# A change to a kernel

A Trainium2 kernel in raw Bass. Each change is traced through the code before it is run; then its result is given, and at the end why.

## The inputs

From the reference program:

~~~python
kernel_name = 'mk_decoder_preln_d2_seqx_r8_1dfb91'
~~~

The reference program's inputs, by name, type and shape:

~~~text
x: float32 [8, 128, 128]
ctx_1024: float32 [8, 128, 128]
mask_Bx1xSxS2_ik1: int32 [8, 1, 128, 128]
L0_attn_W_in: float32 [128, 128]
L0_attn_W_val: float32 [128, 128]
L0_attn_W_q: float32 [128, 128]
L0_attn_W_mix: float32 [4, 128]
L0_attn_W_rout: float32 [128, 128]
L0_attn_W_up: float32 [128, 128]
L0_attn_W_gate: float32 [128, 128]
L0_attn_W_down: float32 [128, 128]
L0_attn_logit_decay: float32 [4, 32]
L0_attn_initial_state: float32 [4, 32]
L0_xattn_Wq: float32 [128, 128]
L0_xattn_bq: float32 [128]
L0_xattn_Wk: float32 [128, 128]
L0_xattn_bk: float32 [128]
L0_xattn_Wv: float32 [128, 128]
L0_xattn_bv: float32 [128]
L0_xattn_Wo: float32 [128, 128]
L0_xattn_bo: float32 [128]
L0_ffn_router_w: float32 [16, 128]
L0_ffn_bias: float32 [16]
L0_ffn_gate_w: float32 [16, 128, 128]
L0_ffn_up_w: float32 [16, 128, 128]
L0_ffn_down_w: float32 [16, 128, 128]
L0_ffn_sh_gate_w: float32 [128, 256]
L0_ffn_sh_up_w: float32 [128, 256]
L0_ffn_sh_down_w: float32 [256, 128]
L1_attn_lt_w_in: float32 [384, 128]
L1_attn_lt_b_in: float32 [384]
L1_attn_lt_w_out: float32 [128, 128]
L1_attn_lt_b_out: float32 [128]
L1_attn_st_w_in: float32 [384, 128]
L1_attn_st_b_in: float32 [384]
L1_attn_st_w_out: float32 [128, 128]
L1_attn_st_b_out: float32 [128]
L1_attn_protos: float32 [8, 128]
L1_attn_fus_w: float32 [128, 256]
L1_attn_fus_b: float32 [128]
L1_ffn_centroids: float32 [8, 128]
L1_ffn_W1: float32 [8, 128, 512]
L1_ffn_b1: float32 [8, 512]
L1_ffn_W2: float32 [8, 512, 128]
L1_ffn_b2: float32 [8, 128]
~~~

## The kernel

This version passes the check below. Parts that the changes do not touch are left out, as marked.

~~~python
from contextlib import ExitStack
import concourse.bass as bass
from concourse import mybir
F32 = mybir.dt.float32
F16 = mybir.dt.float16
BF16 = mybir.dt.bfloat16
I32 = mybir.dt.int32
ALU = mybir.AluOpType
ACT = mybir.ActivationFunctionType
X = mybir.AxisListType.X
B, S, D = 8, 128, 128
H, HD = 16, 8
# ... lines 13 to 21 left out
E0, E0ALL = 16, 18
E1, FC1 = 8, 4
HALF = 4
DEPTH = 3
SEGS = 8
PAD = 8
# ... lines 28 to 33 left out
def program(nc, A, out):
    ctx = ExitStack()
    with ctx:
# ... lines 37 to 66 left out
        r_w = sb("r_w", [128, E0 + E1])
        r_bias = sb("r_bias", [128, E0])
# ... lines 69 to 112 left out
        sg = sb("sg", [128, B, E0])
        sg_b = sb("sg_b", [128, B, E0])
# ... lines 115 to 121 left out
        ranked = sb("ranked", [128, B, E0 + PAD])
        left = sb("left", [128, B, E0 + PAD])
        top8 = sb("top8", [128, B, 8])
        picked = sb("picked", [128, B, E0])
        wsum = sb("wsum", [128, B])
        comb = sb("comb", [128, E0ALL, B])
# ... lines 128 to 146 left out
        bk4, bk5, bk6, bk7 = (pb(f"bk{n}", 512) for n in (4, 5, 6, 7))
        bk7h = bk7[:, :].bitcast(F16)
        bank_a, bank_b = sc[0][:, 0:512], sc[0][:, 512:1024]
        bank_c, bank_d = sc[1][:, 0:512], sc[1][:, 512:1024]
        GATE = (bank_a, bank_b, bk6[:, :])
        UP = (bank_c, bank_d, bk7[:, :])
        AV, SUMS = bk6[:, 0:128], bk6[:, 128:256]
# ... lines 154 to 161 left out
        ln_stats, ln_step, xn_done, xnT_ps, xnT_sb, x_done, x_end = (
            sem(n) for n in ("ln_stats", "ln_step", "xn_done", "xnT_ps", "xnT_sb", "x_done", "x_end"))
        (a_mix_ps, a_mix, a_mixT, a_sub, a_exp, a_proj, a_sig, a_silu, a_upd, a_scan, a_upg, a_qs, a_rs, a_read,
         a_out) = (
            sem("a_" + n) for n in ("mix_ps", "mix", "mixT", "sub", "exp", "proj", "sig", "silu", "upd", "scan",
                                    "upg", "qs", "rs", "read", "out"))
        qk_ps, v_ps, rope_m, rope_rd, qkv_sb, v_sb = (
            sem(n) for n in ("qk_ps", "v_ps", "rope_m", "rope_rd", "qkv_sb", "v_sb"))
# ... lines 170 to 180 left out
        x_hi, x_lo = sem("x_hi"), sem("x_lo")
        c_whi, c_wlo, c_gu, c_silu, c_act, c_ghi, c_glo, c_y, c_acc = (
            sem("c_" + n) for n in ("whi", "wlo", "gu", "silu", "act", "ghi", "glo", "y", "acc"))
        f_whi, f_wlo, f_h, f_gelu, f_hi_d, f_hi_a, f_lo, f_y, f_acc = (
            sem("f_" + n) for n in ("whi", "wlo", "h", "gelu", "hi_d", "hi_a", "lo", "y", "acc"))
        XN_B, XN_C, XN_D, XN_F = 8, 16, 24, 40
        XT_B, XT_C, XT_D, XT_F = 2, 6, 8, 12
        LN_B, LN_C, LN_D, LN_F = 2, 6, 8, 16
        X_HI = {LN_C: 0, LN_F: 2}
        XN_OF = {LN_C: XN_C, LN_F: XN_F}
        XT_OF = {LN_C: XT_C, LN_F: XT_F}
        ROUTED = {LN_C: 0, LN_F: 2}
# ... lines 193 to 212 left out
        def rows_of(p):
            return bk6[:, 256:512] if p.kind == "long" and p.i == 0 else bk5[:, 0:256]
# ... lines 215 to 220 left out
        def attention_b(stage):
            n = B // 2
            for t in range(n + 2):
                stage(cross(t) if t < n else None, cross(t - 1) if 0 <= t - 1 < n else None,
                      cross(t - 2) if t >= 2 else None, nxt=cross(t + 1) if t + 1 < n else None,
                      ahead=LN_C if t == n else None, last=LN_C if t == n + 1 else None)
        def attention_de(stage):
# ... lines 228 to 231 left out
            for t in range(count + 2):
                r, p, q, done = at(t), at(t - 1), at(t - 2), at(t - 3)
                nxt = at(t + 1)
                stage(r, p, q, nxt=nxt if nxt and nxt.kind != "segment" else None,
                      late=done if done and done.kind == "segment" else None,
                      ahead=LN_F if t == count else None, last=LN_F if t == count + 1 else None)
# ... lines 238 to 290 left out
        def _(pool):
# ... lines 292 to 305 left out
            pool.memset(ranked[:, :, E0:], SENTINEL)
            pool.memset(ranked1[:, :, E1:], SENTINEL)
            pool.memset(comb[:, 0:E0ALL - E0, :], 1.0)
# ... lines 309 to 343 left out
            def split_high(p, s):
# ... lines 345 to 352 left out
                elif p.kind == "given":
                    pool.wait_ge(ld_ctx[p.i % 2], 16 * (p.i // 2) + 16)
                    pool.wait_ge(xn_done, XN_D + 2 * p.norm + s + 1)
# ... lines 356 to 372 left out
                qq, kk, _ = parts(r, s)
                qs = q_all[:, s, :].rearrange("p (h c) -> p h c", c=SLOT)
                ks = k_all[:, s, :].rearrange("p (h c) -> p h c", c=SLOT)
                pool.wait_ge(u_hi, r.n + s + 1)
                pool.tensor_tensor(qs[:, :, 16:24], heads(qq), qs[:, :, 0:8], ALU.subtract)
                pool.tensor_tensor(ks[:, :, 8:16], heads(kk), ks[:, :, 0:8], ALU.subtract).then_inc(u_lo, 1)
            def stage(r, p, q, nxt=None, late=None, ahead=None, last=None):
                if p:
                    copy_values(p, 0)
                if r:
                    if r.kind == "segment":
                        segment_rows(r)
                    split_high(r, 0)
                    split_low(r, 0)
                if p:
                    copy_values(p, 1)
                if ahead:
                    rsqrt(ahead, 4, at=4)
                if nxt:
                    at = slot_of(nxt)
                    rsqrt((LN_B if nxt.kind == "cross" else LN_D) + nxt.norm, 2, at=at)
                    if nxt.kind == "given":
                        pool.wait_ge(e_any, 3 * nxt.i + 3)
                        pool.tensor_tensor(rstd_any[:, at:at + 2], rstd[:, at:at + 2], mask_any[:, :, 1], ALU.mult)\
                            .then_inc(e_q, 1)
                if r:
                    split_high(r, 1)
                    split_low(r, 1)
                if r and r.kind == "cross" and r.i:
                    weights_low(r.i - 1, r.i - 1)
                if r and r.kind == "given" and r.i >= 2:
                    weights1_low(r.i - 2, r.i - 2)
            rsqrt(LN_B, 2)
            attention_b(stage)
            def gated_low(n, k):
                pool.wait_ge(c_ghi, n + 1)
# ... lines 409 to 414 stand in the diff
                gated_low(k, k)
            with pool.Fori(1, E0ALL // DEPTH - 1) as p:
                for k in range(2 * DEPTH):
                    if k % 2 == 0:
                        weights_low(DEPTH * p + k // 2 + 1, (k // 2 + 1) % DEPTH)
                    gated_low(2 * DEPTH * p + k, k)
            for k in range(2 * DEPTH):
                if k < 2:
                    weights_low(E0ALL - 2 + k, k + 1)
                gated_low(2 * E0ALL - 2 * DEPTH + k, k)
            rsqrt(LN_D, 2)
            attention_de(stage)
            rsqrt(LN_F + 1, 4)
            weights1_low(2, 0)
            with pool.Fori(1, E1 // 2 - 1) as p:
                for k in range(2):
                    weights1_low(2 * p + k + 1, (k + 1) % 2)
            weights1_low(E1 - 1, 1)
        @block.scalar
        def _(act):
            def evac_xT(dst, src, count):
                act.wait_ge(xnT_ps, count)
                act.activation(dst, src, ACT.Copy).then_inc(xnT_sb, 1)
            def evac_parts(ffn, h):
                t, bank = slice(h * 512, (h + 1) * 512), (bk5, bk6)[h][:, :]
                evac_xT(xnT_all[:, t], bank, XT_OF[ffn] + h + 1)
                act.activation(xT_hi[:, t], bank, ACT.Copy).then_inc(x_hi, 1)
            evac_xT(xnT_all[:, 0:512], bk4[:, :], 1)
            evac_xT(xnT_all[:, 512:1024], bk5[:, :], 2)
            act.wait_ge(a_sub, 1)
            act.activation(mix_e[:, :, :], mix_e[:, :, :], ACT.Exp).then_inc(a_exp, 1)
            act.wait_ge(ld_wa, 32)
            act.activation(decay[:, :], decay_in[:, 0:1], ACT.Sigmoid)
            for h in range(2):
                act.wait_ge(a_proj, h + 1)
                act.activation(wg[:, h * 512:(h + 1) * 512], (bank_a, bank_b)[h], ACT.Sigmoid).then_inc(a_sig, 1)
            for k, (dst, banks) in enumerate(((cand, (bank_c, bank_d)), (local_gate, (bk4[:, :], bk5[:, :])))):
# ... lines 452 to 458 left out
            def weights_high(e, count, slot):
                act.wait_ge(ld_w0[slot], 16 * count)
                if not (isinstance(e, int) and e < DEPTH):
                    act.wait_ge(c_y, 2 * e - 4 if not isinstance(e, int) else
                                1 + max(n for n in range(2 * E0ALL) if place(n)[0] == e - DEPTH))
                act.activation(w0_hi[:, slot, :], w0[:, slot, :], ACT.Copy).then_inc(c_whi, 1)
# ... lines 465 to 472 left out
            def values_in(r, s):
# ... lines 474 to 476 left out
                act.activation(qkv[:, s, 2 * D:], bk6[:, 384:512], ACT.Copy).then_inc(v_sb, 1)
            def inputs(r, s):
                act.wait_ge(u_vpad, r.n - 1 + s)
                act.wait_ge(qk_ps, r.n + s + 1)
                act.activation(qkv[:, s, :], bk5[:, 0:384], ACT.Copy).then_inc(qkv_sb, 1)
# ... lines 482 to 488 left out
            def stage(r, p, q, nxt=None, late=None, ahead=None, last=None):
# ... lines 490 to 506 left out
                    stacks_m(p.n, 0)
                    exp(p.n, 1)
                    exp(p.n, 0)
                if r:
                    if r.kind == "cross" and p:
                        values_in(r, 1)
                    stacks(r.n, 0)
                    if r.kind == "cross" and not p:
                        values_in(r, 1)
                    if r.kind in ("long", "segment"):
                        inputs(r, 1)
                if q and q.kind == "segment":
                    act.wait_ge(d_short_ps, q.i + 1)
                    act.activation(longT[:, :, :].rearrange("p s t -> p (s t)"), bk4[:, 0:256], ACT.Identity,
                                   bias=lt_bo[:, 0:1]).then_inc(d_long, 1)
                if p:
                    stacks_m(p.n + 1, 1)
                if r and r.kind == "cross" and r.i:
                    weights_high(r.i - 1, 1, r.i - 1)
                if r and r.kind == "given" and r.i >= 2:
                    weights1_high(r.i - 2, 1, r.i - 2)
                if ahead:
                    evac_parts(ahead, 0)
                if last:
                    router_exp(last, 0)
            def router_exp(ffn, h):
                some = sg[:, HALF * h:HALF * (h + 1), 0:{LN_C: E0, LN_F: E1}[ffn]]
                act.wait_ge(r_low, ROUTED[ffn] + h + 1)
                act.activation(some, some, ACT.Exp, scale=-1.0).then_inc(r_exp, 1)
            attention_b(stage)
            def silu(n, k):
                act.wait_ge(c_gu, n + 1)
                act.activation(silu_h[:, k % DEPTH, :], GATE[k % DEPTH], ACT.Silu).then_inc(c_silu, 1)
            def gated_high(n, k):
                act.wait_ge(c_act, n + 1)
                act.activation(gated_hi[:, k % DEPTH, :], gated[:, k % DEPTH, :], ACT.Copy).then_inc(c_ghi, 1)
# ... lines 543 to 557 stand in the diff
                    silu(2 * DEPTH * p + k, k)
                    if k % 2 == 0:
                        weights_high(DEPTH * p + k // 2 + 1, p + 1 + (k // 2 + 1) // DEPTH, (k // 2 + 1) % DEPTH)
                    gated_high(2 * DEPTH * p + k, k)
            for k in range(2 * DEPTH):
                silu(2 * E0ALL - 2 * DEPTH + k, k)
                if k < 2:
                    weights_high(E0ALL - 2 + k, E0ALL // DEPTH, k + 1)
                gated_high(2 * E0ALL - 2 * DEPTH + k, k)
            attention_de(stage)
            def gelu(n, k):
                for fc in range(FC1):
                    act.wait_ge(f_h, 4 * n + fc + 1)
                    act.activation(hid[:, k % 2, fc, :], (bank_a, bank_b, bank_c, bank_d)[fc], ACT.Gelu,
                                   bias=w1[:, k // 2, 1024 + fc:1025 + fc]).then_inc(f_gelu, 1)
            def hidden_high(n, k):
                for fc in range(2, FC1):
                    act.wait_ge(f_gelu, 4 * n + fc + 1)
                    act.activation(hid_hi[:, k % 2, fc, :], hid[:, k % 2, fc, :], ACT.Copy).then_inc(f_hi_a, 1)
            for k in range(4):
                if k == 3:
                    weights1_high(2, 2, 0)
                gelu(k, k)
                hidden_high(k, k)
                if k == 0:
                    evac_parts(LN_F, 1)
                    router_exp(LN_F, 1)
                if k == 2:
                    for h in range(2):
                        act.wait_ge(gT_ps, h + 1)
                        act.activation(gatesT[:, h * 512:(h + 1) * 512], (bk6, bk7)[h][0:E1, :], ACT.Copy)\
                           .then_inc(gT_sb, 1)
            with act.Fori(1, E1 // 2 - 1) as p:
                for k in range(4):
                    if k % 2 == 1:
                        weights1_high(2 * p + k // 2 + 1, p + 1 + k // 2, (k // 2 + 1) % 2)
# ... lines 594 to 601 left out
        def _(pe):
            def transposes(dst, first, count, at=0):
                for k in range(count):
                    pe.wait_ge(xn_done, first + k + 1)
# ... lines 606 to 611 left out
            transposes(bk5[:, :], 4, 4, at=4)
            pe.wait_ge(ld_wa, 32)
            W = {name: wa[:, k * D:(k + 1) * D] for k, name in
                 enumerate(("in", "val", "gate", "q", "up", "rout", "down"))}
            pe.wait_ge(xnT_sb, 2)
            for b in range(B):
                mm = pe.matmul(bk6[:, NS * b:NS * b + NS], xnT_all[:, b * S:(b + 1) * S], wa[:, 7 * D:],
# ... lines 619 to 623 left out
            for k, (bank, name) in enumerate(((bank_a, "in"), (bank_b, "in"), (bank_c, "val"), (bank_d, "val"),
                                              (bk4[:, :], "gate"), (bk5[:, :], "gate"))):
                project(bank, name, k % 2)
            pe.wait_ge(a_mix, 1)
            for b in range(B):
                mm = pe.transpose((bk6, bk7)[b // HALF][:, b % HALF * 128:b % HALF * 128 + 128],
                                  mix_rep[:, b, :], ident[:, :])
            mm.then_inc(a_mixT, 1)
            for h in range(2):
# ... lines 633 to 635 left out
                project((bank_c, bank_d)[h], "up", h)
# ... lines 637 to 719 left out
            def read_out(h):
# ... lines 721 to 723 left out
                for b in range(HALF):
# ... lines 725 to 727 left out
                    mm = pe.matmul(dst, local_gate[:, t], W["down"], start=False, stop=True)
                mm.then_inc(a_out, 1)
            def keep_busy(bank, count):
                for _ in range(count):
                    pe.matmul(bank.rearrange("p (g q) -> p g q", g=G), ident_h[:, :],
                              ident_h[:, :].unsqueeze(1).to_broadcast([128, G, S]), start=True, stop=True)
            def normed(r):
                if r.kind == "cross":
                    if r.i:
                        pe.wait_ge(rope_rd, r.n)
                    transposes(bk5[:, 0:256], XN_B + r.n, 2)
# ... lines 739 to 742 left out
            def inputs(r, s, q):
                if r.kind == "cross":
# ... lines 745 to 749 left out
                    add_bias(bk5[:, :], B_QK, 512)
                    out_q = bk5[:, :].rearrange("p (a b c) -> p a b c", a=2, b=2)
# ... lines 752 to 760 left out
                    add_bias(bk6[:, 384:512], B_V, 128)
                    pe.matmul(bk6[:, 384:512], context, wb[:, 4 * D:5 * D], start=False, stop=True,
                              skip_group_check=True).then_inc(v_ps, 1)
                elif r.kind in ("long", "segment"):
# ... lines 765 to 768 left out
                    elif r.i == 0:
                        pe.wait_ge(c_acc, 2 * E0ALL)
                    add_bias(bk5[:, 0:384], bias, 384)
                    pe.matmul(bk5[:, 0:384], xnT[:, s * S:(s + 1) * S], wd[:, at * D:(at + 3) * D],
# ... lines 773 to 834 left out
            def logits(ffn, h):
                bank, weights, width = (bk4, bk5)[h], *{LN_C: (r_w[:, 0:E0], E0), LN_F: (r_w[:, E0:], E1)}[ffn]
                pe.wait_ge(xnT_sb, XT_OF[ffn] + h + 1)
                if h == 0:
                    if ffn == LN_C:
                        pe.wait_ge(x_done, 1 + B // 2)
                    else:
                        pe.wait_ge(x_end, B // 2 - 1)
                for k in range(HALF):
                    b = HALF * h + k
                    mm = pe.matmul(bank[:, width * k:width * (k + 1)], xnT_all[:, b * S:(b + 1) * S], weights,
                                   start=True, stop=True)
                mm.then_inc(r_ps, 1)
            def gate_up(e, n, k):
                slot, h = k // 2 % DEPTH, k % 2
                if isinstance(n, int):
                    e, h = place(n)
                    slot = e % DEPTH
                if h == 0:
                    pe.wait_ge(c_wlo, e + 1)
                t = slice(h * 512, (h + 1) * 512)
                for bank, c in ((GATE[k % DEPTH], slice(0, 128)), (UP[k % DEPTH], slice(128, 256))):
                    pe.matmul(bank, w0_hi[:, slot, c], xT_hi[:, t], start=True, stop=False)
                    pe.matmul(bank, w0_lo[:, slot, c], xT_hi[:, t], start=False, stop=False)
                    mm = pe.matmul(bank, w0_hi[:, slot, c], xT_lo[:, t], start=False, stop=True)
                mm.then_inc(c_gu, 1)
            def hidden(e, n, k, chunks=range(FC1)):
                slot, h = k // 2, k % 2
                if h == 0:
                    pe.wait_ge(f_wlo, e + 1)
                t = slice(h * 512, (h + 1) * 512)
                for fc in chunks:
                    if not (isinstance(n, int) and n == 0):
                        pe.wait_ge(f_gelu, 4 * n - 3 + fc)
                    bank, c = (bank_a, bank_b, bank_c, bank_d)[fc], slice(fc * 128, (fc + 1) * 128)
                    pe.matmul(bank, w1_hi[:, slot, c], xT_hi[:, t], start=True, stop=False)
                    pe.matmul(bank, w1_lo[:, slot, c], xT_hi[:, t], start=False, stop=False)
                    pe.matmul(bank, w1_hi[:, slot, c], xT_lo[:, t], start=False, stop=True).then_inc(f_h, 1)
# ... lines 873 to 878 stand in the diff
                    stack_T(p, 1)
                if r and r.kind == "long" and not p:
                    keep_busy(bank_d, 7)
                if r and r.kind in ("cross", "long"):
                    normed(r)
                if r and not p:
                    keep_busy(bank_d, 2)
                if late:
                    late_transposes(late)
                if q:
# ... lines 889 to 894 stand in the diff
                    inputs(r, 0, q)
                    if r.kind == "segment":
                        segments(r)
                if q:
                    numerators(q.n + 1, 1, r)
                if p:
                    stack_maxima(p, 0, True)
                if q:
                    sums(q.n + 1, 1)
                if late:
                    late_fusion(late)
# ... lines 906 to 911 stand in the diff
                if r and r.kind == "long" and not p:
                    keep_busy(bank_d, 10)
                if r:
                    stack_T(r, 0)
                if p:
                    scores_T(p, 0, 0, True)
                    scores(p, 1, 1)
                if r:
                    inputs(r, 1, q)
                if last:
                    pe.wait_ge(x_lo, X_HI[last] + 1)
                    if last == LN_C:
                        gate_up(0, 0, 0)
                    else:
                        hidden(0, 0, 0, range(2))
                    pe.wait_ge(r_low, ROUTED[last] + 1)
                if q and q.kind == "segment":
                    late_projections(q, r)
                elif q and q.kind != "long":
                    outputs(q)
                if p:
                    numerators(p.n, 0, r)
                    stack_maxima(p, 1, r)
                    sums(p.n, 0)
                if ahead:
                    transposes(bk5[:, :], XN_OF[ahead], 4, at=4)
            read_out(0)
            pe.wait_ge(ready, 4)
            pe.wait_ge(made, 2)
            pe.wait_ge(ld_wb, 7 * 16)
            pe.wait_ge(a_silu, 4)
            keep_busy(bk5[:, :], 18)
            attention_b(stage)
            def down(n, k):
                slot = place(n)[0] % DEPTH if isinstance(n, int) else k // 2 % DEPTH
                pe.wait_ge(c_ghi, n + 1)
                pe.wait_ge(c_glo, n + 1)
                shared = isinstance(n, int) and n < 4
                bank = (bk4, bk5)[place(n)[1] if shared else k % 2]
                if shared and n == 2:
                    pe.wait_ge(r_low, ROUTED[LN_C] + 2)
                if not shared:
                    pe.wait_ge(c_acc, 2 if isinstance(n, int) and n == 4 else n - 1)
                for b in range(HALF):
                    t = slice(b * 128, (b + 1) * 128)
                    first = place(n)[0] == 0 and b == 0 if shared else True
                    dst, g_hi, g_lo = bank[:, t], gated_hi[:, k % DEPTH, t], gated_lo[:, k % DEPTH, t]
                    pe.matmul(dst, g_hi, w0_hi[:, slot, 256:384], start=first, stop=False, skip_group_check=shared)
                    pe.matmul(dst, g_hi, w0_lo[:, slot, 256:384], start=False, stop=False, skip_group_check=shared)
# ... lines 961 to 973 stand in the diff
                for k in range(2 * DEPTH):
                    down(2 * DEPTH * p + k, k)
                    gate_up(DEPTH * p + (k + 3) // 2, 2 * DEPTH * p + k + 3, (k + 3) % (2 * DEPTH))
            last = 2 * E0ALL - 2 * DEPTH
            for k in range(2 * DEPTH):
                down(last + k, k)
                if k < DEPTH:
                    gate_up((last + k + 3) // 2, last + k + 3, k + 3)
            attention_de(stage)
            def mixed(n, k, first):
                slot, h = k // 2, k % 2
                pe.wait_ge(f_hi_d, 2 * n + 2)
                pe.wait_ge(f_hi_a, 2 * n + 2)
                if not first:
                    pe.wait_ge(f_acc, n - 1)
                for b in range(HALF):
                    t = slice(b * 128, (b + 1) * 128)
                    dst = (bk4, bk5)[h][:, t]
                    for fc in range(FC1):
                        c = slice(512 + fc * 128, 512 + (fc + 1) * 128)
                        pe.matmul(dst, hid_hi[:, h, fc, t], w1_hi[:, slot, c], start=b == 0 and fc == 0, stop=False,
                                  skip_group_check=True)
                        pe.matmul(dst, hid_hi[:, h, fc, t], w1_lo[:, slot, c], start=False, stop=False,
                                  skip_group_check=True)
                for fp in range(2):
                    pe.wait_ge(f_lo, 2 * n + fp + 1)
                    for b in range(HALF):
                        t = slice(b * 128, (b + 1) * 128)
                        for fc in (2 * fp, 2 * fp + 1):
                            c = slice(512 + fc * 128, 512 + (fc + 1) * 128)
                            mm = pe.matmul((bk4, bk5)[h][:, t], hid_lo[:, h, fc, t], w1_hi[:, slot, c], start=False,
# ... lines 1005 to 1011 stand in the diff
            for k in range(4):
                hidden((k + 1) // 2, k + 1, (k + 1) % 4)
                mixed(k, k, k < 2)
                if k == 1:
                    pe.wait_ge(r_gates, 2)
                    for b in range(B):
                        mm = pe.transpose((bk6, bk7)[b // HALF][0:E1, b % HALF * 128:b % HALF * 128 + 128],
                                          gates1[:, b, :], ident[:, :])
                        if b % HALF == HALF - 1:
                            mm.then_inc(gT_ps, 1)
                    for h in range(2):
                        pe.wait_ge(gT_sb, h + 1)
                        for b in range(HALF):
                            t = h * 512 + b * 128
                            mm = pe.matmul((bk6, bk7)[h][:, b * 128:(b + 1) * 128], gatesT[:, t:t + 128], b2_sb[:, :],
                                           start=True, stop=True)
                        mm.then_inc(b2_ps, 1)
            with pe.Fori(1, E1 // 2 - 1) as p:
                for k in range(4):
                    hidden(2 * p + (k + 1) // 2, 4 * p + k + 1, (k + 1) % 4)
                    mixed(4 * p + k, k, False)
            last = 2 * E1 - 4
            for k in range(4):
                if k < 3:
                    hidden(E1 - 2 + (k + 1) // 2, last + k + 1, k + 1)
                mixed(last + k, k, False)
        @block.vector
        def _(dve):
            def norm_stats(first, count, group, at=0, early=0):
                dve.sem_inc(wait_held, 1)
                for k in range(early, count):
                    op = dve.bn_stats(stats[:, at + k, :], seq(first + k))
                op.then_inc(ln_stats, 1)
                dve.wait_ge(ln_stats, 2 * group + 1)
                dve.sem_inc(wait_held, 1)
                for k in range(count):
# ... lines 1048 to 1053 left out
            def norm_apply(first, count, group, at=0, scale=rstd):
                dve.wait_ge(ln_step, LN_STEPS * group + LN_STEPS)
                for k in range(count):
                    dve.tensor_scalar(xn[:, at + k, :], seq(first + k), mv[:, at + k, 0:1],
                                      scale[:, at + k:at + k + 1], ALU.subtract, ALU.mult).then_inc(xn_done, 1)
# ... lines 1059 to 1061 left out
            norm_apply(0, 4, 0)
            norm_apply(4, 4, 1, at=4)
            mix = bk6[:, 0:B * NS].rearrange("p (b n) -> p b n", b=B)
# ... lines 1065 to 1099 left out
            def read(h):
# ... lines 1101 to 1105 left out
                dve.tensor_tensor(local_gate[:, t], (bank_c, bank_d)[h], local_gate[:, t], ALU.mult).then_inc(a_upg, 1)
# ... lines 1107 to 1110 left out
                dve.tensor_tensor(states[:, t], (bk6, bk7)[h][:, :], wg[:, t], ALU.mult).then_inc(a_read, 1)
# ... lines 1112 to 1123 left out
            norm_apply(0, 2, LN_B)
            def maxima(p, s, half):
                n, (q_all, _, top) = p.n + s, stacks_of(p)
# ... lines 1127 to 1134 left out
                dve.tensor_scalar(slots[:, :, :, top], m, -1.0 / MAX_SCALE, None, ALU.mult).then_inc(u_mhi, 1)
                dve.wait_ge(u_mhi, n + 1)
                dve.scalar_tensor_tensor(slots[:, :, :, top + 1], m, -1.0 / MAX_SCALE, slots[:, :, :, top],
# ... lines 1138 to 1148 left out
            def rotate(p, s):
# ... lines 1150 to 1153 left out
                dve.tensor_tensor(rope_c[:, s, :], bk5[:, 0:256], rope[:, 0:256], ALU.mult)
                dve.tensor_tensor(rope_s[:, s, :], bk5[:, 256:512], rope[:, 256:512], ALU.mult).then_inc(rope_rd, 1)
# ... lines 1156 to 1232 left out
            def low_part(ffn, h):
                t = slice(h * 512, (h + 1) * 512)
                dve.wait_ge(x_hi, X_HI[ffn] + h + 1)
# ... lines 1236 to 1245 left out
            def top(k, values, rest, width, h):
                half = range(HALF * h, HALF * (h + 1))
                for b in half:
                    op = dve.max(top8[:, b, :], values[:, b, :])
                link(op)
                link(dve.memset(top8[:, of_half(h), k:], SENTINEL))
                for b in half:
                    op = dve.match_replace(rest[:, b, :], top8[:, b, :], values[:, b, :], TAKEN)
                link(op)
                link(dve.tensor_scalar(picked[:, of_half(h), 0:width], rest[:, of_half(h), 0:width], TAKEN, None,
                                      ALU.is_equal))
            def clamp(ffn, h):
                width = {LN_C: E0, LN_F: E1}[ffn]
                dve.wait_ge(r_ps, ROUTED[ffn] + h + 1)
                dve.tensor_scalar(sg[:, of_half(h), 0:width],
                                  (bk4, bk5)[h][:, 0:HALF * width].rearrange("p (b e) -> p b e", b=HALF), -88.0, None,
                                  ALU.max).then_inc(r_low, 1)
            def quads(a, h):
                return a[:, 4 * HALF * h:4 * HALF * (h + 1), :]
            def route_scores(h):
                s = sg[:, of_half(h), :]
                dve.wait_ge(r_exp, ROUTED[LN_C] + h + 1)
                link(dve.tensor_scalar(s, s, 1.0, None, ALU.add))
                link(dve.reciprocal(s, s))
                link(dve.tensor_tensor(sg_b[:, of_half(h), :], s, r_bias[:, :].unsqueeze(1).to_broadcast([128, HALF, E0]),
                                       ALU.add))
            def route_pairs(h):
                quad, sums = sg_b[:, of_half(h), :].rearrange("p b (g c) -> p (b g) c", c=4), quads(pairs, h)
                dve.tensor_tensor(sums[:, :, 0:3], quad[:, :, 0:3], quad[:, :, 1:4], ALU.add)
                dve.tensor_tensor(sums[:, :, 3:5], quad[:, :, 0:2], quad[:, :, 2:4], ALU.add)
                link(dve.tensor_tensor(sums[:, :, 5:6], quad[:, :, 0:1], quad[:, :, 3:4], ALU.add))
                link(dve.tensor_reduce(grp[:, of_half(h), :].rearrange("p b g -> p (b g)"), sums, X, ALU.max))
            def route_compare(h):
                other = grp[:, of_half(h), :].unsqueeze(2).to_broadcast([128, HALF, 4, 4])
                own = grp[:, of_half(h), :].unsqueeze(3).to_broadcast([128, HALF, 4, 4])
                by_group = lambda a: quads(a, h).rearrange("p (b g) c -> p b g c", b=HALF)
                dve.tensor_tensor(by_group(cmp_a), other, own, ALU.is_gt)
                link(dve.tensor_tensor(by_group(cmp_b), other, own, ALU.is_equal))
                lower = small[:, 8:24].rearrange("p (g c) -> p g c", g=4).unsqueeze(1).to_broadcast([128, HALF, 4, 4])
                link(dve.tensor_tensor(by_group(cmp_b), by_group(cmp_b), lower, ALU.mult))
                link(dve.tensor_tensor(quads(cmp_a, h), quads(cmp_a, h), quads(cmp_b, h), ALU.add))
            def route_select(h):
                rank, sel, out_of = (a[:, of_half(h), :] for a in (g_rank, g_sel, g_out))
                link(dve.tensor_reduce(rank.rearrange("p b g -> p (b g)"), quads(cmp_a, h), X, ALU.add))
                dve.tensor_scalar(sel, rank, 2.0, None, ALU.is_lt)
                link(dve.tensor_scalar(out_of, rank, 2.0, -1.0, ALU.is_lt, ALU.add))
                wide = lambda a: a.unsqueeze(3).to_broadcast([128, HALF, 4, 4])
                scores = sg_b[:, of_half(h), :].rearrange("p b (g c) -> p b g c", c=4)
# ... lines 1294 to 1302 stand in the diff
                link(dve.reciprocal(total, total))
                link(dve.scalar_tensor_tensor(comb[:, E0ALL - E0:, of_half(h)].rearrange("p e b -> p b e"), s, 2.5,
                                              total.unsqueeze(2).to_broadcast([128, HALF, E0]), ALU.mult, ALU.mult))
            def route1_scores(h):
                s, r = sg[:, of_half(h), 0:E1], ranked1[:, of_half(h), 0:E1]
                dve.wait_ge(r_exp, ROUTED[LN_F] + h + 1)
                link(dve.tensor_scalar(s, s, 1.0, None, ALU.add))
                link(dve.reciprocal(r, s))
                top(2, ranked1, left1, E1, h)
            def route1_weights(h):
                s, r, total = sg[:, of_half(h), 0:E1], ranked1[:, of_half(h), 0:E1], wsum[:, of_half(h)]
                link(dve.tensor_tensor(s, r, picked[:, of_half(h), 0:E1], ALU.mult))
                link(dve.tensor_reduce(total, s, X, ALU.add))
                link(dve.reciprocal(total, total))
                wide = total.unsqueeze(2).to_broadcast([128, HALF, E1])
                dve.tensor_tensor(gates1[:, of_half(h), :], s, wide, ALU.mult).then_inc(r_gates, 1)
                link(dve.tensor_tensor(comb1[:, :, of_half(h)].rearrange("p e b -> p b e"), s, wide, ALU.mult))
            def stage(r, p, q, nxt=None, late=None, ahead=None, last=None):
                if p:
                    maxima(p, 0, 0)
                if q:
                    normalise(q, 0)
                if p:
                    maxima(p, 0, 1)
                if r and r.kind == "cross":
                    rotate(r, 0)
                if r and r.kind == "cross" and not p:
                    add_read(1)
                    dve.wait_ge(x_done, 2)
                if r and r.kind == "segment":
                    counts(r)
                if ahead:
                    if ahead == LN_C:
                        dve.wait_ge(x_done, 4)
                    else:
                        dve.wait_ge(x_end, 2)
                    norm_stats(0, 4, ahead, at=4)
                if last:
                    low_part(last, 0)
                    clamp(last, 0)
                if last == LN_F:
# ... lines 1344 to 1348 left out
                if last == LN_C:
# ... lines 1350 to 1352 left out
                if last == LN_C:
                    route_pairs(0)
                if last == LN_F:
# ... lines 1356 to 1358 left out
                if ahead:
                    norm_apply(0, 4, ahead, at=4)
# ... lines 1361 to 1380 left out
                if nxt:
# ... lines 1382 to 1384 left out
                        scale = rstd_any
                    if r and r.kind == "segment":
                        dve.wait_ge(d_lx, 9 * r.i + 9)
                    norm_apply(2 * nxt.i, 2, (LN_B if nxt.kind == "cross" else LN_D) + nxt.norm, at=at, scale=scale)
                if q and q.kind in ("cross", "given"):
                    outputs(q)
                if last:
                    if last == LN_C:
                        dve.wait_ge(x_done, 5)
                    else:
                        dve.wait_ge(x_end, 3)
                    early_stats(4, 2)
            dve.wait_ge(ready, 4)
            dve.wait_ge(made, 2)
            dve.wait_ge(ld_wb, 7 * 16)
            attention_b(stage)
            dve.wait_ge(x_done, 2 + B // 2)
            def add_experts(y, done, weights, e, n, k, h, before):
                dve.wait_ge(y, n + 1)
                if before is not None:
                    dve.wait_ge(done, before + 1)
                for b in range(HALF):
                    bb = HALF * h + b
                    w = weights[:, e, bb:bb + 1] if isinstance(e, int) else one(weights[:, bass.ds(e, 1), bb:bb + 1])
                    op = dve.scalar_tensor_tensor(x_all[:, bb, :], (bk4, bk5)[k % 2][:, b * 128:(b + 1) * 128], w,
                                                  x_all[:, bb, :], ALU.mult, ALU.add)
                op.then_inc(done, 1)
            def add_shared(h):
                xs = x_all[:, of_half(h), :].rearrange("p b d -> p (b d)")
                dve.wait_ge(c_y, 2 * h + 2)
                dve.tensor_tensor(xs, (bk4, bk5)[h][:, :], xs, ALU.add).then_inc(c_acc, 2)
            def gate(n, k):
                dve.wait_ge(c_silu, n + 1)
                dve.tensor_tensor(gated[:, k % DEPTH, :], UP[k % DEPTH], silu_h[:, k % DEPTH, :], ALU.mult)\
                   .then_inc(c_act, 1)
            def of_step(n):
# ... lines 1421 to 1448 stand in the diff
                    add_experts(c_y, c_acc, comb, DEPTH * p + k // 2, n, k, k % 2, n - 2)
                    gate(2 * DEPTH * p + k + 3, k + 3)
            last = 2 * E0ALL - 2 * DEPTH
            for k in range(2 * DEPTH):
                if k == 2 * DEPTH - 1:
                    norm_apply(0, 2, LN_D)
                add_experts(c_y, c_acc, comb, *of_step(last + k))
                if k < DEPTH:
                    gate(last + k + 3, k + 3)
                if k == DEPTH:
                    dve.wait_ge(c_acc, last + k + 1)
                    norm_stats(0, 2, LN_D)
            dve.wait_ge(c_acc, 2 * E0ALL)
            attention_de(stage)
            dve.wait_ge(x_end, B // 2)
            def hidden_high(n, k):
                for fc in range(2):
                    dve.wait_ge(f_gelu, 4 * n + fc + 1)
                    dve.tensor_copy(hid_hi[:, k % 2, fc, :], hid[:, k % 2, fc, :]).then_inc(f_hi_d, 1)
            def hidden_low(n, k, fp):
                fc = slice(2 * fp, 2 * fp + 2)
                dve.wait_ge((f_hi_d, f_hi_a)[fp], 2 * n + 2)
                dve.tensor_tensor(hid_lo[:, k % 2, fc, :], hid[:, k % 2, fc, :], hid_hi[:, k % 2, fc, :],
                                  ALU.subtract).then_inc(f_lo, 1)
            def split_hidden(n, k):
                hidden_high(n, k)
                hidden_low(n, k, 0)
                hidden_low(n, k, 1)
            norm_stats(4, 4, LN_F + 1, early=2)
            hidden_high(0, 0)
            norm_apply(4, 4, LN_F + 1)
            hidden_low(0, 0, 0)
            low_part(LN_F, 1)
            clamp(LN_F, 1)
            hidden_low(0, 0, 1)
            route1_scores(1)
            split_hidden(1, 1)
            route1_weights(1)
            for h in range(2):
                xs = x_all[:, of_half(h), :].rearrange("p b d -> p (b d)")
                dve.wait_ge(b2_ps, h + 1)
                op = dve.tensor_tensor(xs, (bk6, bk7)[h][:, :], xs, ALU.add)
            link(op)
            for k in range(2):
                add_experts(f_y, f_acc, comb1, 0, k, k, k, None)
                split_hidden(k + 2, k)
            with dve.Fori(1, E1 // 2) as p:
                for k in range(4):
                    n = 4 * p + k - 2
                    add_experts(f_y, f_acc, comb1, 2 * p - 1 + k // 2, n, k, k % 2, n - 2)
                    split_hidden(4 * p + k, k)
            for k in range(2):
                add_experts(f_y, f_acc, comb1, E1 - 1, 2 * E1 - 2 + k, k, k, 2 * E1 - 4 + k)
def kernel(**inputs):
# ... lines 1503 to 1518 left out
    gate = np.concatenate([a[R0 + "sh_gate_w"].reshape(D, 2, 128).transpose(1, 0, 2), a[R0 + "gate_w"]])
    up = np.concatenate([a[R0 + "sh_up_w"].reshape(D, 2, 128).transpose(1, 0, 2), a[R0 + "up_w"]])
    down = np.concatenate([a[R0 + "sh_down_w"].reshape(2, 128, D), a[R0 + "down_w"]])
    fus = T(L1 + "fus_w")
    arrays = {
# ... lines 1524 to 1545 left out
        "w0": np.concatenate([gate, up, down], axis=2),
# ... lines 1547 to 1558 left out
~~~

## The check

Each version is built for the chip and then run in the instruction-level simulator with its race detector on. The run must end, and the outputs must be finite and agree with the reference within bounds. A version can fail by a data race, a semaphore race, a deadlock, NaN or inf, wrong values, a read of memory that it has not written, or a refusal by the build. The simulator fills memory that was never written with NaN and refuses most reads of bytes that still belong to an earlier tile.

## Change 1, to the kernel above

~~~diff
--- before.py
+++ after.py
@@ -409,6 +409,7 @@
                 pool.tensor_tensor(gated_lo[:, k % DEPTH, :], gated[:, k % DEPTH, :], gated_hi[:, k % DEPTH, :],
                                    ALU.subtract).then_inc(c_glo, 1)
             rsqrt(LN_C + 1, 4)
+            pool.wait_ge(xn_done, XN_C + B)
             for k in range(2 * DEPTH):
                 if k == 4:
                     weights_low(DEPTH, 0)
@@ -543,15 +544,16 @@
             silu(0, 0)
             silu(1, 1)
             gated_high(0, 0)
+            gated_high(1, 1)
             evac_parts(LN_C, 1)
-            gated_high(1, 1)
             silu(2, 2)
             gated_high(2, 2)
+            silu(3, 3)
             router_exp(LN_C, 1)
-            for k in range(3, 2 * DEPTH):
+            gated_high(3, 3)
+            weights_high(DEPTH, 2, 0)
+            for k in range(4, 2 * DEPTH):
                 silu(k, k)
-                if k == 4:
-                    weights_high(DEPTH, 2, 0)
                 gated_high(k, k)
             with act.Fori(1, E0ALL // DEPTH - 1) as p:
                 for k in range(2 * DEPTH):
@@ -873,6 +875,8 @@
             def stage(r, p, q, nxt=None, late=None, ahead=None, last=None):
                 if p:
                     scores(p, 0, 0)
+                if p and not q:
+                    keep_busy(bk6[:, :], 7)
                 if q:
                     scores_T(q, 1, 1, p)
                 if p:
@@ -889,6 +893,8 @@
                     scores_T(q, 1, 0, p)
                 if last:
                     logits(last, 0)
+                    pe.wait_ge(x_hi, X_HI[last] + 1)
+                    keep_busy(bk5[:, :], 4)
                 if p:
                     scores(p, 0, 1)
                 if r:
@@ -906,6 +912,8 @@
                 if p:
                     scores(p, 1, 0)
                     scores_T(p, 0, 1, True)
+                if ahead:
+                    keep_busy(bk5[:, :], 4)
                 if r and r.kind == "cross" and not p:
                     read_out(1)
                     keep_busy(bank_d, 2)
@@ -961,13 +969,15 @@
                     mm = pe.matmul(dst, g_lo, w0_hi[:, slot, 256:384], start=False, stop=True, skip_group_check=shared)
                 mm.then_inc(c_y, 1)
             gate_up(1, 1, 1)
+            keep_busy(bk5[:, :], 13)
             transposes(bk6[:, :], XN_C + 4, 4)
             down(0, 0)
             logits(LN_C, 1)
+            down(1, 1)
             pe.wait_ge(x_lo, 2)
             gate_up(0, 2, 2)
             for k in range(2 * DEPTH):
-                if k:
+                if k >= 2:
                     down(k, k)
                 gate_up((k + 3) // 2, k + 3, (k + 3) % (2 * DEPTH))
             with pe.Fori(1, E0ALL // DEPTH - 1) as p:
@@ -1005,7 +1015,9 @@
                                            stop=fc == FC1 - 1, skip_group_check=True)
                 mm.then_inc(f_y, 1)
             hidden(0, 0, 0, range(2, FC1))
+            keep_busy(bk5[:, :], 12)
             transposes(bk6[:, :], XN_F + 4, 4)
+            keep_busy(bk5[:, :], 2)
             logits(LN_F, 1)
             pe.wait_ge(x_lo, 4)
             pe.wait_ge(r_low, ROUTED[LN_F] + 2)
@@ -1294,9 +1306,10 @@
                 r4 = ranked[:, of_half(h), 0:E0].rearrange("p b (g c) -> p b g c", c=4)
                 link(dve.tensor_tensor(r4, scores, wide(sel), ALU.mult))
                 link(dve.tensor_tensor(r4, r4, wide(out_of), ALU.add))
+            def route_top(h):
+                top(4, ranked, left, E0, h)
             def route_weights(h):
                 s, total = sg[:, of_half(h), :], wsum[:, of_half(h)]
-                top(4, ranked, left, E0, h)
                 link(dve.tensor_tensor(s, s, picked[:, of_half(h), :], ALU.mult))
                 link(dve.tensor_reduce(total, s, X, ALU.add))
                 link(dve.tensor_scalar(total, total, 1e-20, None, ALU.add))
@@ -1421,28 +1434,31 @@
                 return place(n)[0], n, n, place(n)[1], last_of_half(n)
             norm_stats(4, 4, LN_C + 1, early=2)
             gate(0, 0)
+            gate(1, 1)
+            norm_apply(4, 4, LN_C + 1)
             route_compare(0)
-            norm_apply(4, 4, LN_C + 1)
-            gate(1, 1)
             route_select(0)
             low_part(LN_C, 1)
             clamp(LN_C, 1)
+            route_top(0)
+            gate(2, 2)
             add_shared(0)
+            gate(3, 3)
             route_weights(0)
-            gate(2, 2)
             route_scores(1)
-            gate(3, 3)
             route_pairs(1)
+            gate(4, 4)
+            add_shared(1)
             route_compare(1)
-            gate(4, 4)
+            gate(5, 5)
             route_select(1)
-            gate(5, 5)
-            add_shared(1)
             gate(6, 6)
+            route_top(1)
+            add_experts(c_y, c_acc, comb, *of_step(4))
+            gate(7, 7)
             route_weights(1)
-            for k in range(4, 6):
-                add_experts(c_y, c_acc, comb, *of_step(k))
-                gate(k + 3, k + 3)
+            add_experts(c_y, c_acc, comb, *of_step(5))
+            gate(8, 8)
             with dve.Fori(1, E0ALL // DEPTH - 1) as p:
                 for k in range(2 * DEPTH):
                     n = 2 * DEPTH * p + k
~~~

### Trace

1. Hunks in order.
 - Pool: a wait `xn_done >= XN_C + B` before the gated-low loop.
 - ACT: `gated_high(1)` goes before `evac_parts(LN_C, 1)`, `silu(3)` before `router_exp`, and `weights_high(DEPTH, 2, 0)` before `silu(4)`.
 - PE stage: `keep_busy(bk6, 7)` when p and not q; in `last`, a wait on `x_hi` and `keep_busy(bk5, 4)`; in `ahead`, `keep_busy(bk5, 4)`.
 - PE after attention B: `keep_busy(bk5, 13)`, and `down(1,1)` before `gate_up(0,2,2)`.
 - PE in the second ffn: `keep_busy(bk5, 12)` and `keep_busy(bk5, 2)`.
 - DVE: `top` is split out as `route_top`; gates, `add_shared` and `add_experts(4)`/`(5)` are reordered.

2. Pool wait: 16 + 8 = 24. Can it deadlock? The last four increments come from `norm_apply(4, 4, LN_C + 1)`. On DVE these follow gate(0) and gate(1), which need `c_silu` 1 and 2. Those need `c_gu` 1 and 2, and PE issues both gate_ups without any `c_glo`. The `ln_step` input comes from `rsqrt(LN_C + 1, 4)`, which precedes the new wait on Pool. The wait is met.

3. `down(1,1)` early. `shared` is true, place is (1,0), the bank is bk4 and `first` is false, so it adds to down(0). It waits for `c_ghi` 2 and `c_glo` 2. ACT now runs gated_high(1) before evac_parts, and DVE runs gate(1) before norm_apply. Pool passes 24 and runs gated_low(0) and (1). logits(1) writes bk5 while down writes bk4, so they do not meet. The loop from `k >= 2` does not repeat down(1).

4. Ring slots of three. gate_up(3) rewrites bank_a/bank_c after down(0), and gate_up(4) rewrites bank_b/bank_d after down(1). gate_up(5) rewrites bk6/bk7 after down(2). Each down waited for the high and low parts of its `gated`, hence for silu and gate. silu(3) into `silu_h` slot 0 waits for `c_gu` 4, which is behind down(0). gate(3) into `gated` slot 0 is behind `c_silu` 4. A middle trip: gate(6) needs `c_gu` 7, behind down(3), so slot 0 is free.

5. Could the ACT/DVE order hang?
 - silu(2) needs gate_up(2), which needs `x_lo` 2 from low_part(1), earlier on DVE than gate(2).
 - router_exp(1) needs `r_low` 2 from clamp(1), also earlier. route_scores(1) needs `r_exp` 2, behind silu(3), whose gate_up(3) needs no later DVE work.
 - weights_high(3) waits for `c_y` 1 + 2 = 3, so down(2). That needs gated_high(2), gated_low(2) and `r_low` 2, all earlier. gate_up(4) stands before down(2) and needs `c_wlo` 3, supplied in attention B.
 - add_shared(1) waits for `c_y` 4: down(3) needs gate(3), gated_high(3) and gated_low(3), all earlier.
 - add_experts(4) waits for `c_y` 5. down(4) needs `c_acc` 2 and gate(4), both earlier.
 - gate(7) needs silu(7). ACT first passes weights_high(4), with `c_y` 4, and gated_high(6) from gate(6), which is earlier.
 - add_experts(5) needs down(5) with `c_acc` 4, from add_shared(1). gate(8) needs gate_up(8) after down(5). No cycle.

6. Routing data. `route_top(h)` writes `picked` for half h before `route_weights(h)` reads it. route_top(0) follows route_select(0), and route_top(1) follows route_select(1). add_experts(4) is half 0 and reads `comb` for half 0, written in route_weights(0). add_experts(5) is half 1 and follows route_weights(1). `c_acc` counts 2, 4, 5, 6 as before.

7. keep_busy on bk5 after the attentions. Who still reads bk5? It holds the half-0 transposes, copied by `evac_parts(ffn, 0)`. PE waited for `x_lo` at X_HI + 1 before gate_up(0) or hidden(0), so copy and low part are done. logits(…, 1) writes bk5 later on the same PE queue, and the Trainium skill (PSUM page) states that matmuls complete in program order. The copy before it in `last` waits for `x_hi`, which follows both ACT reads of bk5. The operands of low_part are left out; its only printed dependence is `x_hi`.

8. r is None. In attention B p's rows were read out of bk5 by rotate before stack_T(p, 1) could be fed, and scores(p, 1, 0) precedes the filler. The final transposes into bk5 come later on PE. No reader is left open in the printed lines.

9. `keep_busy(bk6[:, :], 7)` with p and not q. This is t = 1, where it writes columns 0 to 511. In attention D/E, p is the first long: `inputs` for long writes `bk5[:, 0:384]` and no part of bk6, so bk6 holds nothing awaited beyond early rows.
 In attention B, p is cross(0). At t = 0 PE runs `inputs(r, 1, q)`, ending in `pe.matmul(bk6[:, 384:512], context, ...).then_inc(v_ps, 1)`. That is V for s = 1. Its reader is ACT: `act.activation(qkv[:, s, 2 * D:], bk6[:, 384:512], ACT.Copy).then_inc(v_sb, 1)`.

10. Is that read ordered before the filler? ACT at t = 0 with p None runs `stacks(r.n, 0)` and then `if r.kind == "cross" and not p: values_in(r, 1)`. PE at t = 0 ends with inputs(r, 1) after stack_T(r, 0), and ahead and last are off. PE at t = 1 runs `scores(p, 0, 0)` and then the filler directly. scores for s = 0 needs the s = 0 stacks, the ACT work just before values_in(r, 1). Reaching that count says nothing of the following ACT instruction.
 `keep_busy` contains no wait at all. `stack_T(p, 1)`, the next thing tied to s = 1, is after it. The next wait that would naturally protect columns 384 to 511 belongs to `inputs(r, 0, q)`, also later.

11. Could the body of scores wait for `v_sb` 2? It is left out. Scores take q and k only; V is used through Pool's copy_values and numerators, later. Nothing printed gives scores(p, 0, 0) a reason to wait for V of s = 1. If it does not, PE writes the bank while or before ACT copies from it. The PSUM page states that a TensorE write against a ScalarE read in one bank and quadrant is a collision, whichever columns are touched, and `start=True` would destroy V as well.

12. Second-ffn fillers: bk5 is free until logits(LN_F, 1). `mixed(1)` opens bk5 with start at b = 0 and follows the `r_low` wait. The shape [128, 512] split into G by S matches the earlier use on bk5. No further fault.

13. Weighing. The reordering of gates and experts holds. The one access without a closing line is the bk6 filler at t = 1 of attention B against ACT's `values_in(r, 1)`. An unseen wait in scores could close it, which keeps some doubt. The forecast is a data race on bk6, met before any wrong output is compared.

Verdict before the run: it fails with a data race (chance of passing: 42 in 100).

### Result

The version failed with a data race.

~~~text
PsumBankConflict: PSUM bank conflict (core 0): Activation READ(bk6) and the earlier PE WRITE(bk6) both use PSUM bank 6, partitions 0-31, and nothing orders them: the earlier instruction is PE instruction #107 and engine Activation is only synchronized with PE instructions through #92.
Prior Instruction I-1722 :  PE Matmult out=[dt.float32@bk6_set:[[512, 128], [1, 512]]] in=[dt.float16@ident_h_set:[[128, 128], [0, 4], [1, 128]], dt.float16@ident_h_set:[[128, 128], [1, 128]]] start_tensor_calc=True stop_tensor_calc=True tile_size=(128, 128) tile_position=(0, 0) 
Current Instruction I-820 : ACT Activation wait:S[v_ps]>=2 out=[dt.float32@qkv_set+640:[[768, 128], [1, 128]]] in=[dt.float32@bk6_set+384:[[512, 128], [1, 128]], 0, 1, 0] func=ActivationFunctionType.Copy  update:S[v_sb]++1
~~~

## Trying a fix

Steps 9 to 11 found it: ACT's `values_in` read at `bk6_set+384`, waiting for `v_ps` >= 2, meets the added 512-column filler, PE instruction #107. ACT's knowledge of PE ends at #92. The filler needs `v_sb` 2 first.

~~~diff
--- before.py
+++ after.py
@@ -877,4 +877,6 @@
                     scores(p, 0, 0)
                 if p and not q:
+                    if p.kind == "cross":
+                        pe.wait_ge(v_sb, p.n + 2)
                     keep_busy(bk6[:, :], 7)
                 if q:
~~~

At t = 1 of attention B `p.n` is 0, so PE waits for both V copies. ACT makes the second from inputs PE already issued at t = 0, so no cycle forms. The third `v_sb` increment needs V that PE produces after this wait. In attention D/E the wait is skipped. What remains open is a hidden fault: an unprinted reader of bk6 or bk5 under one of the fillers. Chance of passing: 82 in 100.

The patched version passed the check.

The run confirms that PE's wait for `v_sb` closes the conflict and that the build, end and values hold; the patched version was not run on a chip. It cures the fault with the one order that was missing, and gives up overlap of the filler with the second V copy. That `p.n` is 0 for the first cross item rests on a left-out definition.

## Why change 1 failed

The rule that decides the case is on the Trainium skill's PSUM page: accesses of different engines are to be ordered by bank and quadrant, not by address. Before the change PE put no filler into bk6 straight after `scores(p, 0, 0)`. Its next printed products for that bank come later in the stage, likely behind waits on left-out lines.

A chip could be harmed (not run): overlap is a PSUM collision with wrong reads and a run that ends with status 1004, and a filler that finishes first replaces V with the identity product.

The trace in hindsight. The forecast of the trace was right, and steps 9 to 11 decided it. Step 8 rests on left-out readers of bk5. Step 7 leaves the operands of `low_part` open, and they stay unprinted. Step 9 takes the first item of the second attention to be a long; `at` is left out, but the printed `if r and r.kind == "long" and not p:` points the same way. That step passes over the "early rows" too lightly: `rows_of` names `bk6[:, 256:512]` for the first long, and the lines that write and read those columns are left out. The patch adds no wait there, so the filler's safety in the second attention rests on left-out lines and on the run that passed. Step 11 left open what `scores` waits for; the message settles it, since the filler ran before the copy that raises `v_sb`, so no wait on PE before the filler can have required that copy. The patched version keeps the reordered gates and experts, the early `down(1, 1)`, the Pool wait and all the fillers, so the simulator finds no fault in what steps 2 to 8 and 12 closed.

To carry over. When a dummy matmul is added to keep PE busy, list every access by another engine to the bank and quadrants it writes that may still be open, and find an order that puts each before the filler, such as a wait on PE that implies the read is done. The semaphore of the product that is read does not imply it.
